# A change to a kernel

A Trainium2 kernel in Tile for eight cores. Each change is traced through the code before it is run; then its result is given, and at the end why.

## The inputs

From the reference program:

~~~python
kernel_name = 'mk_recurrent_d1_jaxref_r8_442af5'
~~~

The reference program's inputs, by name, type and shape, before any split over the cores:

~~~text
L0_attn_x: bfloat16 [2, 1024, 512]
L0_attn_Wq: bfloat16 [512, 512]
L0_attn_Wkv: bfloat16 [512, 256]
L0_attn_Wo: bfloat16 [512, 512]
L0_attn_bo: bfloat16 [512]
L0_ffn_gate_w: bfloat16 [1376, 512]
L0_ffn_up_w: bfloat16 [1376, 512]
L0_ffn_down_w: bfloat16 [512, 1376]
L0_ffn_gate_a: bfloat16 [16, 512]
L0_ffn_gate_b: bfloat16 [1376, 16]
L0_ffn_up_a: bfloat16 [16, 512]
L0_ffn_up_b: bfloat16 [1376, 16]
L0_ffn_down_a: bfloat16 [16, 1376]
L0_ffn_down_b: bfloat16 [512, 16]
~~~

## The kernel

This version passes the check below.

~~~python
from contextlib import ExitStack
import concourse.bass as bass
import concourse.tile as tile
from concourse import mybir
BF = mybir.dt.bfloat16
F16 = mybir.dt.float16
F32 = mybir.dt.float32
ALU = mybir.AluOpType
ACTF = mybir.ActivationFunctionType
PSUM = bass.MemoryType.PSUM
D = 512
HID = 1376
SH = HID // 8
RANK = 16
NT = 11
SBW = 2 * 4 * SH + NT * 64
SHIFT = 320.0
EPS = 1e-5
FFN_FROM = 4
QUOTA = 2048
GROUPS = [list(range(8))]
def input_shard_spec():
    return {}
def hw(t):
    return 128 if t < 10 else HID - 1280
def kernel(tc: tile.TileContext, ins: dict, outs: list) -> None:
    nc = tc.nc
    ins = {k: v[:] for k, v in ins.items()}
    x = ins["L0_attn_x"]
    out = outs[0][:]
    pid = nc.partition_id()
    c = pid % 4
    b = pid // 4
    with (
        tc.tile_pool(name="const", bufs=1) as cp,
        tc.tile_pool(name="work", bufs=2) as wp,
        tc.tile_pool(name="pp", bufs=8) as pp,
        tc.tile_pool(name="ps_s", bufs=3, space=PSUM) as ps_s,
        tc.tile_pool(name="ps_a", bufs=1, space=PSUM) as ps_a,
        tc.tile_pool(name="ps_m", bufs=1, space=PSUM) as ps_m,
        tc.manual_schedule(),
    ):
        ve, ac, gp, pe = nc.vector, nc.scalar, nc.gpsimd, nc.tensor
        xown = cp.tile([128, 2, 512], BF, name="xown")
        xv = x.rearrange("b (t i f) d -> b f i t d", t=2, i=128, f=4)
        nc.sync.dma_start(out=xown[:, 0, :], in_=xv[bass.ds(b, 1), bass.ds(c, 1), :, 0, :])
        ac.dma_start(out=xown[:, 1, :], in_=xv[bass.ds(b, 1), bass.ds(c, 1), :, 1, :])
        wkv = cp.tile([128, 4, 256], BF, name="wkv")
        nc.sync.dma_start(out=wkv[:], in_=ins["L0_attn_Wkv"].rearrange("(k p) n -> p k n", p=128))
        wq = cp.tile([128, 4, 512], BF, name="wq")
        gub = cp.tile([86, 2, 2, 16], BF, name="gub")
        gua = cp.tile([112, 2, 2, 512], BF, name="gua")
        dwa = cp.tile([80, HID], BF, name="dwa")
        db = cp.tile([64, 16], BF, name="db")
        ones_f = cp.tile([128, 128], F32, name="ones_f")
        zz = cp.tile([128, 512], BF, name="zz")
        ve.memset(ones_f[:], 1.0)
        ve.memset(zz[:], 0.0)
        ve.memset(gua[64:96, :, :, :], 0.0)
        wo = cp.tile([128, 4, 512], BF, name="wo")
        bo = cp.tile([1, 512], BF, name="bo")
        def fsl(n):
            return ins[n][bass.ds(pid * SH, SH), :].rearrange("(f p) d -> p f d", p=86)
        for a, n in enumerate(("gate", "up")):
            nc.sync.dma_start(out=gub[:, a, :, :], in_=fsl(f"L0_ffn_{n}_b"))
            nc.sync.dma_start(out=gua[0:86, a, :, :], in_=fsl(f"L0_ffn_{n}_w"))
            nc.sync.dma_start(out=gua[96:112, a, :, :], in_=ins[f"L0_ffn_{n}_a"].unsqueeze(1).to_broadcast([16, 2, 512]))
        nc.sync.dma_start(out=wq[:], in_=ins["L0_attn_Wq"].rearrange("(k p) n -> p k n", p=128))
        nc.sync.dma_start(out=db[:], in_=ins["L0_ffn_down_b"][bass.ds(pid * 64, 64), :])
        for f in range(2):
            for r0, r1, src in (
                (0, 64, ins["L0_ffn_down_w"][bass.ds(pid * 64, 64), :]),
                (64, 80, ins["L0_ffn_down_a"]),
            ):
                nc.sync.dma_start(
                    out=dwa[r0:r1, f * 688 : f * 688 + 688].rearrange("p (r s) -> p r s", r=8),
                    in_=src.rearrange("p (r f s) -> f p r s", r=8, f=2)[f],
                )
        ident_f = cp.tile([128, 128], F32, name="ident_f")
        id16 = cp.tile([128, 128], F16, name="id16")
        idb = cp.tile([128, 128], BF, name="idb")
        rgu = cp.tile([112, 2, 2, 86], BF, name="rgu")
        rdn = cp.tile([80, 64], BF, name="rdn")
        onesb = cp.tile([1, 128], BF, name="onesb")
        epst = cp.tile([128, 1], F32, name="epst")
        rowi = cp.tile([128, 1], F32, name="rowi")
        mrow = cp.tile([128, 4, 32], F32, name="mrow")
        ve.memset(epst[:], EPS)
        gp.affine_select(
            out=ident_f[:], in_=ones_f[:], pattern=[[-1, 128]], compare_op=ALU.is_equal,
            fill=0.0, base=0, channel_multiplier=1,
        )
        for g in range(4):
            gp.iota(
                rowi[32 * g : 32 * g + 32, :], pattern=[[0, 1]], base=0, channel_multiplier=1,
                allow_small_or_imprecise_dtypes=True,
            )
        for g in range(4):
            gp.iota(
                mrow[32 * g : 32 * g + 32, :, :], pattern=[[1, 4], [4, 32]], base=-g, channel_multiplier=-4,
                allow_small_or_imprecise_dtypes=True,
            )
        ve.memset(rgu[64:96, :, :, :], 0.0)
        wkvv = wkv[:].rearrange("p k (h g a e) -> p k h g a e", h=2, g=4, a=2)
        wk2 = cp.tile([128, 4, 4, 2, 16], BF, name="wk2")
        wv2 = cp.tile([128, 4, 2, 4, 16], BF, name="wv2")
        wq2 = cp.tile([128, 4, 4, 4, 2, 16], BF, name="wq2")
        wqv = wq[:].rearrange("p k (g h r e) -> p k h r g e", g=4, h=2, r=4)
        vaug = cp.tile([128, 2, 8, 4, 32], F16, name="vaug")
        vz = vaug[:].rearrange("p b j g e -> p (b j g) e")
        gp.memset(vz[:, :, 16:32], 0.0)
        gp.memset(vz[:, :, 16:17], 1.0)
        tab = cp.tile([128, 2, 5], F32, name="tab")
        sel = cp.tile([128, 2, 5], F32, name="sel")
        m4 = cp.tile([128, 4, 32], BF, name="m4")
        mask = cp.tile([128, 32], BF, name="mask")
        selv = cp.tile([128, 64], F16, name="selv")
        own, nown, e16, qb, qm = ([sel[:, h, i : i + 1] for h in range(2)] for i in range(5))
        half = (b, 1 - b)
        xnT = cp.tile([128, 4, 256], F16, name="xnT")
        kT = [[cp.tile([128, 4, 128], F16, name=f"kT{h}{q}") for q in range(2)] for h in range(2)]
        qT = [[cp.tile([128, 4, 128], F16, name=f"qT{h}{t}") for t in range(2)] for h in range(2)]
        stats = cp.tile([128, 2, 6], F32, name="stats")
        mv = cp.tile([128, 2, 2], F32, name="mv")
        sd = cp.tile([128, 2], F32, name="sd")
        rs = cp.tile([128, 2], F32, name="rs")
        kb = cp.tile([128, 2], F32, name="kb")
        kvs = cp.tile([128, 2, 8, 32], F16, name="kvs")
        kraw = cp.tile([128, 8, 8, 32], F16, name="kraw")
        vraw = cp.tile([128, 8, 8, 32], F16, name="vraw")
        def busy(n):
            pz = ps_m.tile([128, 512], F32, name="pz", tag="m")
            for _ in range(n):
                pe.matmul(pz[:], zz[:, 0:128], zz[:], start=True, stop=True)
        def place_wq():
            for h in range(2):
                for rep in range(4):
                    ve.tensor_copy(wq2[:, :, rep, :, bass.ds(half[h], 1), :].squeeze(3), wqv[:, :, h, rep])
        send = cp.tile([128, SBW], BF, name="send")
        wgu = cp.tile([128, 8, 2, 8, 86], BF, name="wgu")
        wdn = cp.tile([128, 8, NT, 64], BF, name="wdn")
        wguf = wgu[:].rearrange("p a f r s -> p a (f r s)")
        def prep_bt():
            pb = ps_s.tile([128, 4, 86], F32, name="mb", tag="S")
            for a in range(2):
                for f in range(2):
                    pe.matmul(
                        pb[96:112, 2 * a + f, :], gub[:, a, f, :], idb[0:86, 0:86], start=True, stop=True,
                        tile_position=(0, 96),
                    )
            ac.copy(rgu[96:112].rearrange("p a f s -> p (a f) s"), pb[96:112])
        def prep_bd():
            pb = ps_s.tile([128, 64], F32, name="mbd", tag="S")
            pe.matmul(pb[64:80], db[:], idb[0:64, 0:64], start=True, stop=True, tile_position=(0, 64))
            ve.tensor_copy(rdn[64:80], pb[64:80])
        def prep_gu(a, k2):
            pw = ps_s.tile([128, 2, SH], F32, name="mw", tag="S")
            for kk in range(2):
                k = 2 * k2 + kk
                for f in range(2):
                    pe.matmul(
                        pw[:, kk, f * 86 : f * 86 + 86], gua[:, a, f, k * 128 : k * 128 + 128], rgu[:, a, f, :],
                        start=True, stop=True,
                    )
            sv = send[:, 0 : 8 * SH].rearrange("p (f a s) -> p a f s", f=2, a=8)
            ac.copy(sv[:, 4 * a + 2 * k2 : 4 * a + 2 * k2 + 2], pw[:].rearrange("p k (f s) -> p k f s", f=2))
        def prep_dn(t0, t1):
            pd = ps_m.tile([128, 8, 64], F32, name="md", tag="m")
            for t in range(t0, t1):
                m = hw(t)
                pe.matmul(pd[0:m, t - t0, :], dwa[:, 128 * t : 128 * t + m], rdn[:], start=True, stop=True)
            o0 = 8 * SH + t0 * 64
            nfull = min(t1, 10) - t0
            ve.tensor_scalar(
                send[:, o0 : o0 + 64 * nfull], pd[:, 0:nfull, :].rearrange("p t d -> p (t d)"), 0.5, None, op0=ALU.mult
            )
            if t1 == 11:
                ve.tensor_scalar(
                    send[0:96, SBW - 64 : SBW], pd[0:96, 2, :], 0.5, None, op0=ALU.mult
                )
        ve.tensor_copy(id16[:], ident_f[:])
        ve.tensor_copy(idb[:], ident_f[:])
        ve.tensor_copy(selv[:], id16[:, bass.ds(b * 64, 64)])
        for t in range(2):
            ve.bn_stats(stats[:, t, :], xown[:, t, :])
            ve.bn_aggr(mv[:, t, :], stats[:, t, :])
            ac.activation(sd[:, t : t + 1], mv[:, t, 1:2], ACTF.Sqrt, bias=epst[:])
        warm = cp.tile([128, 1], F32, name="warm")
        ac.activation(warm[:], sd[:, 1:2], ACTF.Exp, scale=-1.0)
        xns = []
        for t in range(2):
            ve.reciprocal(rs[:, t : t + 1], sd[:, t : t + 1])
            xn = wp.tile([128, 512], F16, name="xn")
            ve.tensor_scalar(
                xn[:], xown[:, t, :], mv[:, t, 0:1], rs[:, t : t + 1], op0=ALU.subtract, op1=ALU.mult
            )
            xns.append(xn)
        for h in range(2):
            ve.tensor_copy(wk2[:, :, :, bass.ds(half[h], 1), :].squeeze(3), wkvv[:, :, h, :, 0, :])
        pts = []
        busy(10)
        for t in range(2):
            pt = ps_s.tile([128, 4, 128], F16, name="mt", tag="S")
            for k in range(4):
                pe.transpose(pt[:, k, :], xns[t][:, k * 128 : k * 128 + 128], id16[:])
            pts.append(pt)
        ve.tensor_copy(xnT[:, :, 0:128], pts[0][:])
        ac.copy(xnT[:, :, 128:256], pts[1][:])
        for h in range(2):
            ve.tensor_copy(wv2[:, :, h, :, :], wkvv[:, :, h, :, 1, :])
        ve.tensor_copy(rgu[0:86].rearrange("p a f s -> p (a f) s"), idb[0:86, 0:86].unsqueeze(1).to_broadcast([86, 4, 86]))
        ve.tensor_copy(rdn[0:64], idb[0:64, 0:64])
        ve.memset(send[96:128, SBW - 64 : SBW], 0.0)
        prep_bt()
        busy(1)
        ve.tensor_scalar(tab[:, 0, 0:1], rowi[:], 16.0, None, op0=ALU.is_lt)
        ve.tensor_scalar(tab[:, 1, 0:1], rowi[:], 16.0, None, op0=ALU.is_ge)
        ve.tensor_scalar(tab[:, 0, 2:3], rowi[:], 16.0, None, op0=ALU.is_equal)
        ve.tensor_scalar(tab[:, 1, 2:3], rowi[:], 0.0, None, op0=ALU.is_equal)
        ve.tensor_scalar(tab[:, :, 1:2], tab[:, :, 0:1], -1.0, None, op0=ALU.mult)
        ve.tensor_scalar(tab[:, :, 3:4], tab[:, :, 2:3], -SHIFT, None, op0=ALU.mult)
        ve.tensor_scalar(tab[:, :, 4:5], tab[:, :, 2:3], -1.0, 1.0, op0=ALU.mult, op1=ALU.add)
        for h in range(2):
            ve.tensor_copy(sel[:, h : h + 1, :], tab[:, bass.ds(half[h], 1), :])
        place_wq()
        kf = kvs[:].rearrange("p a j s -> p a (j s)")
        pk = []
        for a, w in enumerate((wk2, wv2)):
            p_ = ps_s.tile([128, 256], F32, name="mk", tag="S")
            for k in range(4):
                pe.matmul(
                    p_[:], w[:, k].rearrange("p a b e -> p (a b e)"), xnT[:, k, :], start=k == 0, stop=k == 3,
                )
            pk.append(p_)
        ac.copy(kf[:, 0, :], pk[0][:])
        ac.copy(kf[:, 1, :], pk[1][:])
        for a in range(2):
            for k2 in range(2):
                prep_gu(a, k2)
        prep_bd()
        stack = ExitStack()
        cc = stack.enter_context(
            tc.collective(replica_groups=GROUPS, shared_outs=[kraw[:], vraw[:], wgu[:], wdn[:]], sems=5)
        )
        incs = [
            cc.remote_dma_broadcast_einops(
                dst[:], kvs[:, a], remote_sem=cc.sems[a], repeat="R p j s -> S p j R s"
            )
            for a, dst in enumerate((kraw, vraw))
        ]
        for f in range(2):
            incs.append(cc.remote_dma_broadcast_einops(
                wgu[:, :, f], send[:, 4 * SH * f : 4 * SH * (f + 1)].rearrange("p (a s) -> p a s", a=8),
                remote_sem=cc.sems[2 + f], repeat="R p a s -> S p a R s",
            ))
        for a, dst in enumerate((kraw[:], vraw[:], wgu[:, :, 0], wgu[:, :, 1])):
            cc.wait_inc(cc.sems[a], incs[a], acquire=[dst])
        def send_down():
            inc = cc.remote_dma_broadcast_einops(
                wdn[:], send[:, 8 * SH :].rearrange("p (t d) -> p t d", d=64),
                remote_sem=cc.sems[4], repeat="R p t d -> S p R t d",
            )
            cc.wait_inc(cc.sems[4], inc, acquire=[wdn[:]])
            stack.close()
        qraw = cp.tile([128, 4, 128], F16, name="qraw")
        pqs = []
        def q_mm(t):
            if t == 0:
                pq = ps_s.tile([128, 4, 128], F32, name="mq0", tag="S")
            else:
                pq = ps_m.tile([128, 4, 128], F32, name="mq", tag="m")
            for rep in range(4):
                for k in range(4):
                    pe.matmul(
                        pq[:, rep, :], wq2[:, k, rep].rearrange("p g z e -> p (g z e)"),
                        xnT[:, k, 128 * t : 128 * t + 128], start=k == 0, stop=k == 3,
                    )
                if rep == 1:
                    yield 1024
            if t == 0:
                ac.activation(qT[0][t][:], pq[:], ACTF.Identity, bias=qb[0], scale=qm[0])
                pqs.append(pq)
            else:
                ac.copy(qraw[:], pq[:])
                for h in range(2):
                    gp.tensor_scalar(qT[h][t][:], qraw[:], qm[h], qb[h], op0=ALU.mult, op1=ALU.add)
            yield 1024
        def k_recv(h, q):
            if q == 0:
                ve.tensor_scalar(
                    kb[:, h : h + 1], kraw[:, 0, 4 * h, 0:1], nown[h], e16[h], op0=ALU.mult, op1=ALU.add
                )
            ve.tensor_scalar(
                kT[h][q][:].rearrange("p j (c s) -> p j c s", c=4),
                kraw[:, 4 * q : 4 * q + 4, 4 * h : 4 * h + 4, :], own[h], kb[:, h : h + 1], op0=ALU.mult, op1=ALU.add,
            )
        def v_recv(h, q):
            pv = ps_m.tile([128, 4, 64], F32, name="mvv", tag="m")
            for jj in range(4):
                pe.matmul(
                    pv[:, jj, :], vraw[:, 4 * q + jj, 4 * h : 4 * h + 4, :].rearrange("p c s -> p (c s)"),
                    selv[:], start=True, stop=True,
                )
            ve.tensor_copy(vaug[:, h, 4 * q : 4 * q + 4, :, 0:16], pv[:].rearrange("p j (g e) -> p j g e", g=4))
        pending = []
        hid = cp.tile([128, NT + 1, 256], BF, name="hid")
        g2 = cp.tile([128, 2, 512], F32, name="g2")
        ctxT = [cp.tile([128, 4, 128], BF, name=f"ctx{t}") for t in range(2)]
        def ffn_up():
            for t in range(NT):
                m = hw(t)
                pg = ps_m.tile([128, 2, 256], F32, name="mg", tag="m")
                for a in (1, 0):
                    for k in range(4):
                        pe.matmul(
                            pg[0:m, a, :],
                            wguf[:, 4 * a + k, 128 * t : 128 * t + m], xnT[:, k, :], start=k == 0, stop=k == 3,
                        )
                sb = wp.tile([128, 2, 256], F32, name="sb")
                ve.tensor_copy(sb[0:m], pg[0:m])
                def post(t=t, m=m, sb=sb):
                    th = wp.tile([128, 256], F32, name="th")
                    ac.activation(th[0:m], sb[0:m, 0, :], ACTF.Tanh, scale=0.5)
                    gu = wp.tile([128, 256], F32, name="gu")
                    gp.tensor_tensor(gu[0:m], sb[0:m, 0, :], sb[0:m, 1, :], op=ALU.mult)
                    ve.scalar_tensor_tensor(hid[0:m, t, :], th[0:m], 1.0, gu[0:m], op0=ALU.add, op1=ALU.mult)
                pending.append(post)
                yield 2048
        def ffn_down(t):
            pf = ps_m.tile([128, 512], F32, name="mf", tag="m")
            for u in range(NT):
                m = hw(u)
                pe.matmul(
                    pf[:].rearrange("p (r d) -> p r d", r=8),
                    hid[0:m, u, t * 128 : t * 128 + 128],
                    wdn[0:m, :, u, :],
                    start=u == 0, stop=u == NT - 1,
                )
                if u % 3 == 2:
                    yield 1536
            sb = wp.tile([128, 512], F32, name="sb2")
            ve.tensor_copy(sb[:], pf[:])
            def post():
                th = wp.tile([128, 512], F32, name="th2")
                ac.activation(th[:], sb[:], ACTF.Tanh, scale=0.5)
                ve.scalar_tensor_tensor(g2[:, t, :], th[:], 1.0, sb[:], op0=ALU.add, op1=ALU.mult)
            pending.append(post)
            yield 0
        every = [[cp.tile([128, 8, 256], BF, name=f"every{t}{q}") for q in range(2)] for t in range(2)]
        def wo_mm(t, us, first, last):
            if first:
                pos[t] = ps_m.tile([128, 512], F32, name="mo", tag="m")
                pe.matmul(pos[t][:], onesb[:], bo[:], start=True, stop=False)
            for u in us:
                pe.matmul(pos[t][:], ctxT[t][:, u, :], wo[:, u, :], start=False, stop=last and u == us[-1])
        pos = {}
        def finish(t):
            y = wp.tile([128, 512], F32, name="y")
            yo = wp.tile([128, 512], BF, name="yo")
            with tc.collective(replica_groups=GROUPS, shared_outs=[e[:] for e in every[t]], sems=2) as cc:
                incs = []
                for q in range(2):
                    qs = slice(256 * q, 256 * q + 256)
                    ve.scalar_tensor_tensor(y[:, qs], pos[t][:, qs], 0.5, g2[:, t, qs], op0=ALU.mult, op1=ALU.mult)
                    ve.tensor_tensor(yo[:, qs], y[:, qs], xown[:, t, qs], op=ALU.add)
                    incs.append(cc.remote_dma_broadcast_einops(
                        every[t][q][:], yo[:, qs], remote_sem=cc.sems[q], repeat="R p f -> S p R f"
                    ))
                for q in range(2):
                    cc.wait_inc(cc.sems[q], incs[q], acquire=[every[t][q][:]])
            for q in range(2):
                qs = slice(256 * q, 256 * q + 256)
                for bb in range(2):
                    (nc.sync if bb == 0 or t == 0 else nc.scalar).dma_start(
                        out=out[bb].rearrange("(t i c) d -> t i c d", t=2, i=128, c=4)[t][:, :, qs],
                        in_=every[t][q][:, 4 * bb : 4 * bb + 4, :],
                    )
        def sets_of(t):
            d = 4 * t
            return [[(d, 0, 0)], [(d + 1, 32, 0), (d + 3, 96, 384)], [(d + 2, 64, 0)]] + [[(j, 0, 0)] for j in range(d)]
        sets = [
            (t, h, js, n == 0, n == 2 + 4 * t)
            for t in range(2) for h in range(2) for n, js in enumerate(sets_of(t))
        ]
        Os = {}
        def scores(st):
            t, h, js = st[:3]
            S = [ps_s.tile([128, 2, 512], F32, name="S", tag="S") for _ in range(2)]
            for j, i0, c0 in js:
                n = 128 - i0
                for g in range(4):
                    pe.matmul(
                        S[g // 2][:, g % 2, c0 : c0 + 4 * n].rearrange("p (r n) -> p r n", r=4),
                        kT[h][j // 4][32 * g : 32 * g + 32, j % 4, :],
                        qT[h][t][32 * g : 32 * g + 32, :, i0:128],
                        start=True, stop=True,
                    )
            return S
        def expo(st, S):
            P = pp.tile([128, 2, 512], BF, name="P")
            j, i0, c0 = st[2][-1]
            w = c0 + 4 * (128 - i0)
            ac.activation(P[:, :, 0:w], S[:, :, 0:w], ACTF.Exp, scale=0.25)
            return P
        def masks(st, P):
            t, h, js = st[:3]
            for j, i0, c0 in js:
                n = 128 - i0
                if j >= 4 * t:
                    dv = P[:, :, c0 : c0 + 4 * n].rearrange("p g (r n) -> p g r n", r=4)[:, :, :, 0:32]
                    ve.tensor_tensor(
                        dv, dv, mask[:].unsqueeze(1).unsqueeze(1).to_broadcast([128, 2, 4, 32]), op=ALU.mult
                    )
        def pv(st, Ps):
            t, h, js = st[:3]
            if st[3]:
                Os[t, h] = ps_a.tile([128, 4, 128], F32, name="O", tag="O")
            O = Os[t, h]
            for j, i0, c0 in js:
                n = 128 - i0
                for g in range(4):
                    pe.matmul(
                        O[32 * g : 32 * g + 32, :, i0:128], vaug[:, h, j, g, :],
                        Ps[g // 2][:, g % 2, c0 : c0 + 4 * n].rearrange("p (r n) -> p r n", r=4),
                        start=st[3], stop=st[4], tile_position=(0, 32 * g),
                    )
        def norm(t, h):
            osb = wp.tile([128, 4, 128], BF, name="osb")
            if (t, h) == (1, 1):
                ac.copy(osb[:, 0:2], Os[t, h][:, 0:2])
                ve.tensor_copy(osb[:, 2:4], Os[t, h][:, 2:4])
            else:
                ve.tensor_copy(osb[:], Os[t, h][:])
            yield 0
            tp = ps_a.tile([128, 6, 128], BF, name="tp", tag="O")
            pt, pc = tp[:, 0:4], tp[:, 4:6]
            for r in range(4):
                pe.transpose(pt[:, r, :], osb[:, r, :], idb[:])
            R = wp.tile([128, 4, 4], F32, name="R")
            ptv = pt.rearrange("p r (g e) -> p r g e", g=4)
            ve.reciprocal(R[:], ptv[:, :, :, 16])
            cq = wp.tile([128, 4, 4, 16], BF, name="cq")
            ve.tensor_tensor(
                cq[:].rearrange("p g r e -> p r g e"), ptv[:, :, :, 0:16],
                R[:].unsqueeze(3).to_broadcast([128, 4, 4, 16]), op=ALU.mult,
            )
            yield 512
            for u in range(2):
                pe.transpose(pc[:, u, :], cq[:, 2 * u : 2 * u + 2].rearrange("p g r e -> p (g r e)"), idb[:])
            ve.tensor_copy(ctxT[t][:, 2 * h : 2 * h + 2, :], pc)
            yield 256
        def fill1():
            yield from ffn_up()
            yield from ffn_down(0)
            wo_mm(0, range(2), True, False)
            yield 1536
            wo_mm(0, range(2, 4), False, True)
            finish(0)
            yield 1024
            yield from ffn_down(1)
            wo_mm(1, range(2), True, False)
            yield 1536
        for gl in range(2):
            for h in range(2):
                nc.sync.dma_start(
                    out=wo[64 * gl : 64 * gl + 64, 2 * h : 2 * h + 2, :],
                    in_=ins["L0_attn_Wo"].rearrange("(gp gl h p) d -> gl h p gp d", gp=2, gl=2, h=2, p=64)[gl, h],
                )
        nc.sync.dma_start(out=bo[:], in_=ins["L0_attn_bo"].unsqueeze(0))
        for _ in q_mm(0):
            pass
        ve.tensor_scalar(m4[:], mrow[:], 0.0, None, op0=ALU.is_ge)
        ve.tensor_copy(mask[:].unsqueeze(1), m4[:, bass.ds(c, 1), :])
        ve.memset(onesb[:], 1.0)
        k_recv(0, 0)
        busy(3)
        f1 = fill1()
        def flush():
            for f in pending:
                f()
            pending.clear()
        def fill(n):
            credit[0] += QUOTA
            while credit[0] > 0:
                c_ = next(f1, None)
                if c_ is None:
                    break
                credit[0] -= c_
        credit = [0]
        Q1 = q_mm(1)
        old, newf, nf = None, None, None
        for n, st in enumerate(sets):
            S = scores(st)
            P0 = expo(st, S[0])
            if n == 0:
                ve.tensor_scalar(qT[1][0][:], pqs[0][:], qm[1], qb[1], op0=ALU.mult, op1=ALU.add)
                k_recv(1, 0)
            flush()
            if old is not None:
                for P in old[1]:
                    masks(old[0], P)
            P1 = expo(st, S[1])
            if nf is not None:
                next(nf)
                fill(n)
                next(nf)
            elif n < FFN_FROM + 2:
                busy(2)
            if old is not None:
                pv(*old)
                if old[0][4]:
                    newf = norm(old[0][0], old[0][1])
                    next(newf)
            if n == 0:
                v_recv(0, 0)
                v_recv(1, 0)
            elif n == 1:
                prep_dn(0, 8)
            elif n == 2:
                prep_dn(8, 11)
                send_down()
            elif n == 3:
                for _ in Q1:
                    pass
            elif n == 4:
                k_recv(0, 1)
                v_recv(0, 1)
            elif n == 5:
                k_recv(1, 1)
                v_recv(1, 1)
            if n >= FFN_FROM and nf is None:
                fill(n)
            nf, newf = newf, None
            old = (st, (P0, P1))
        flush()
        pv(*old)
        fin = norm(1, 1)
        next(fin)
        for _ in f1:
            flush()
        flush()
        for _ in fin:
            pass
        wo_mm(1, range(2, 4), False, True)
        finish(1)
~~~

## The check

Each version is built for the chip and then run in the instruction-level simulator with its race detector on. The run must end, and the outputs must be finite and agree with the reference within bounds. A version can fail by a data race, a semaphore race, a deadlock, NaN or inf, wrong values, a read of memory that it has not written, or a refusal by the build. The simulator fills memory that was never written with NaN and refuses most reads of bytes that still belong to an earlier tile. Tile gives a tile its slot at its first write; tiles of one tag take their slots in the order in which the code first writes them, while other ready work may be reordered; a deadlock over slots is found when the kernel is built.

## Change 1, to the kernel above

~~~diff
--- before.py
+++ after.py
@@ -266,7 +266,7 @@
         pqs = []
         def q_mm(t):
             if t == 0:
-                pq = ps_s.tile([128, 4, 128], F32, name="mq0", tag="S")
+                pq = ps_a.tile([128, 4, 128], F32, name="mq0", tag="O")
             else:
                 pq = ps_m.tile([128, 4, 128], F32, name="mq", tag="m")
             for rep in range(4):
@@ -294,15 +294,19 @@
                 kT[h][q][:].rearrange("p j (c s) -> p j c s", c=4),
                 kraw[:, 4 * q : 4 * q + 4, 4 * h : 4 * h + 4, :], own[h], kb[:, h : h + 1], op0=ALU.mult, op1=ALU.add,
             )
-        def v_recv(h, q):
-            pv = ps_m.tile([128, 4, 64], F32, name="mvv", tag="m")
-            for jj in range(4):
-                pe.matmul(
-                    pv[:, jj, :], vraw[:, 4 * q + jj, 4 * h : 4 * h + 4, :].rearrange("p c s -> p (c s)"),
-                    selv[:], start=True, stop=True,
-                )
-            ve.tensor_copy(vaug[:, h, 4 * q : 4 * q + 4, :, 0:16], pv[:].rearrange("p j (g e) -> p j g e", g=4))
-        pending = []
+        def v_recv(q):
+            pv = ps_m.tile([128, 2, 4, 64], F32, name="mvv", tag="m")
+            for h in range(2):
+                for jj in range(4):
+                    pe.matmul(
+                        pv[:, h, jj, :], vraw[:, 4 * q + jj, 4 * h : 4 * h + 4, :].rearrange("p c s -> p (c s)"),
+                        selv[:], start=True, stop=True,
+                    )
+            for h in range(2):
+                ve.tensor_copy(
+                    vaug[:, h, 4 * q : 4 * q + 4, :, 0:16], pv[:, h].rearrange("p j (g e) -> p j g e", g=4)
+                )
+        pending, late = [], []
         hid = cp.tile([128, NT + 1, 256], BF, name="hid")
         g2 = cp.tile([128, 2, 512], F32, name="g2")
         ctxT = [cp.tile([128, 4, 128], BF, name=f"ctx{t}") for t in range(2)]
@@ -323,7 +327,9 @@
                     ac.activation(th[0:m], sb[0:m, 0, :], ACTF.Tanh, scale=0.5)
                     gu = wp.tile([128, 256], F32, name="gu")
                     gp.tensor_tensor(gu[0:m], sb[0:m, 0, :], sb[0:m, 1, :], op=ALU.mult)
-                    ve.scalar_tensor_tensor(hid[0:m, t, :], th[0:m], 1.0, gu[0:m], op0=ALU.add, op1=ALU.mult)
+                    late.append(lambda: ve.scalar_tensor_tensor(
+                        hid[0:m, t, :], th[0:m], 1.0, gu[0:m], op0=ALU.add, op1=ALU.mult
+                    ))
                 pending.append(post)
                 yield 2048
         def ffn_down(t):
@@ -343,7 +349,9 @@
             def post():
                 th = wp.tile([128, 512], F32, name="th2")
                 ac.activation(th[:], sb[:], ACTF.Tanh, scale=0.5)
-                ve.scalar_tensor_tensor(g2[:, t, :], th[:], 1.0, sb[:], op0=ALU.add, op1=ALU.mult)
+                late.append(lambda: ve.scalar_tensor_tensor(
+                    g2[:, t, :], th[:], 1.0, sb[:], op0=ALU.add, op1=ALU.mult
+                ))
             pending.append(post)
             yield 0
         every = [[cp.tile([128, 8, 256], BF, name=f"every{t}{q}") for q in range(2)] for t in range(2)]
@@ -455,6 +463,8 @@
             wo_mm(0, range(2), True, False)
             yield 1536
             wo_mm(0, range(2, 4), False, True)
+            flush(pending)
+            flush(late)
             finish(0)
             yield 1024
             yield from ffn_down(1)
@@ -467,18 +477,18 @@
                     in_=ins["L0_attn_Wo"].rearrange("(gp gl h p) d -> gl h p gp d", gp=2, gl=2, h=2, p=64)[gl, h],
                 )
         nc.sync.dma_start(out=bo[:], in_=ins["L0_attn_bo"].unsqueeze(0))
-        for _ in q_mm(0):
-            pass
+        for t in range(2):
+            for _ in q_mm(t):
+                pass
         ve.tensor_scalar(m4[:], mrow[:], 0.0, None, op0=ALU.is_ge)
         ve.tensor_copy(mask[:].unsqueeze(1), m4[:, bass.ds(c, 1), :])
         ve.memset(onesb[:], 1.0)
         k_recv(0, 0)
-        busy(3)
         f1 = fill1()
-        def flush():
-            for f in pending:
+        def flush(q):
+            for f in q:
                 f()
-            pending.clear()
+            q.clear()
         def fill(n):
             credit[0] += QUOTA
             while credit[0] > 0:
@@ -487,7 +497,6 @@
                     break
                 credit[0] -= c_
         credit = [0]
-        Q1 = q_mm(1)
         old, newf, nf = None, None, None
         for n, st in enumerate(sets):
             S = scores(st)
@@ -495,16 +504,16 @@
             if n == 0:
                 ve.tensor_scalar(qT[1][0][:], pqs[0][:], qm[1], qb[1], op0=ALU.mult, op1=ALU.add)
                 k_recv(1, 0)
-            flush()
             if old is not None:
                 for P in old[1]:
                     masks(old[0], P)
+            flush(pending)
             P1 = expo(st, S[1])
             if nf is not None:
                 next(nf)
                 fill(n)
                 next(nf)
-            elif n < FFN_FROM + 2:
+            elif n < FFN_FROM:
                 busy(2)
             if old is not None:
                 pv(*old)
@@ -512,33 +521,31 @@
                     newf = norm(old[0][0], old[0][1])
                     next(newf)
             if n == 0:
-                v_recv(0, 0)
-                v_recv(1, 0)
+                v_recv(0)
             elif n == 1:
                 prep_dn(0, 8)
             elif n == 2:
                 prep_dn(8, 11)
                 send_down()
             elif n == 3:
-                for _ in Q1:
-                    pass
-            elif n == 4:
                 k_recv(0, 1)
-                v_recv(0, 1)
-            elif n == 5:
                 k_recv(1, 1)
-                v_recv(1, 1)
+                v_recv(1)
             if n >= FFN_FROM and nf is None:
                 fill(n)
+            flush(late)
             nf, newf = newf, None
             old = (st, (P0, P1))
-        flush()
+        flush(pending)
+        flush(late)
         pv(*old)
         fin = norm(1, 1)
         next(fin)
         for _ in f1:
-            flush()
-        flush()
+            flush(pending)
+            flush(late)
+        flush(pending)
+        flush(late)
         for _ in fin:
             pass
         wo_mm(1, range(2, 4), False, True)
~~~

### Trace

1. The diff, in order.
 - `q_mm(0)`: `mq0` moves from `ps_s` tag "S" to `ps_a` tag "O".
 - `v_recv(q)`: one `mvv` tile [128, 2, 4, 64] F32 in `ps_m` tag "m" holds both halves.
 - `late` list: the `hid` write and the `g2` write become lambdas.
 - `fill1`: both lists are flushed before `finish(0)`.
 - `q_mm(1)` runs before the loop; `busy(3)` goes.
 - `flush(q)` takes a list.
 - In the loop, `masks` precedes `flush(pending)`, `busy(2)` stops at n=4, the second receives move to n=3, and `flush(late)` is added at the end.
 - The tail flushes both lists.

2. Is there PSUM room? The largest "S" tile is [128, 2, 512] F32, 4 KiB, so two banks times three slots gives 6. "O" holds `mq0` (4·128·4 = 2048 B), `O` (2048 B) and `tp` (6·128·2 = 1536 B): one bank. `mvv` is 2·4·64·4 = 2048 B: one bank. The total stays 8.

3. Can `mq0` in the single "O" slot block `O`? Its readers are the activation into `qT[0][0]` and, at n=0, `ve.tensor_scalar(qT[1][0][:], pqs[0][:], ...)`. The first `O` write is in `pv(*old)` at n=1, since `old` is None at n=0. That Vector read waits on the `mq0` matmuls and `sel`, neither of which depends on `O`. The slot is free before its next writer, with no cycle. Only t=0 appends to `pqs`, so index 0 is right.

4. `q_mm(1)` early: it reads `wq2` (from `place_wq`, traced earlier) and `xnT`, writes `mq` in "m", and is evacuated by `ac.copy(qraw...)`. GpSimd then reads `qraw`, `qm`, `qb`, all SBUF, so the bar on GpSimd accesses to PSUM is not met here. The next "m" user is `busy(2)` at n=0, which waits on that copy. Could the GpSimd work stand ahead of `send_down` and hold it? It needs only `qraw` and `sel`, both available without the later broadcast. `qT[h][1]` is first read in `scores` at n=6. No loop of waits forms.

5. `v_recv(0)` at n=0: eight matmuls, each `start=True, stop=True`, land at distinct columns of one bank. The Trainium skill's PSUM page says a starting matmul clears written bits over the bank but leaves data, and here nothing accumulates afterwards. So each 64-column result survives. The two copies write `vaug[:, h, 0:4, :, 0:16]`; columns 16 to 31 come from the earlier `gp.memset`. Input `pv[:, h]` is [128, 4, 64], and "p j (g e)" with g=4 gives [128, 4, 4, 16], matching the output. The local name `pv` hides the function only inside `v_recv`. First use is `pv` at n=1: written.

6. Receives at n=3: `kraw` and `vraw` for all eight ranks were acquired by the `wait_inc` lines before the loop. `kb[:, 0:1]` is set by `k_recv(0, 0)` and `kb[:, 1:2]` at n=0, so `k_recv(h, 1)` reads written bytes. The first set with j ≥ 4 is index 6 (sets number 3+3+7+7 = 20, n = 0..19). `mvv` follows `md` of `prep_dn(8, 11)` in "m", whose readers are the `send` copies. Order holds.

7. Do the lambdas bind late? In `ffn_up`, `post(t=t, m=m, sb=sb)` has own defaults, and `th`, `gu` are locals of that call, so each lambda keeps its own t and tiles. In `ffn_down`, `t`, `sb` belong to one generator frame per call, and `th` to one `post`. `flush(pending)` appends to `late`, a different list from the one being iterated. `flush` is defined before `f1` is first advanced.

8. Are `hid` reads emitted before the delayed writes? `QUOTA` is 2048 and each `ffn_up` step yields 2048, so fills n=4..14 emit t=0..10. One fill occurs per iteration, either in the `nf` branch (n=4, 7, 14) or at the end. For t=10: filled at n=14, `post` at n=15, `hid` write after the fill at n=15. `ffn_down(0)`: at n=15 credit 2048 runs u=0..5 (two yields of 1536, credit -1024); n=16, credit 1024, u=6..8 (-512); n=17, credit 1536, u=9,10. `hid[..., 5]` was written at n=10 and `hid[..., 10]` at n=15. A read two iterations after its write.

9. `g2`: at n=17 `ffn_down(0)` ends with yield 0, then `wo_mm(0, range(2))` yields 1536, credit 0. At n=18 `flush(pending)` runs `post`, putting the `g2` lambda in `late`; the fill then does `wo_mm(0, 2..3)`, and `flush(late)` inside `fill1` emits the write before `finish(0)` reads `g2[:, 0, qs]`. Without that line the end-of-iteration flush would be too late; with it, the read is covered. `ctxT[0]` was complete at n=7.

10. The rest of n=18 and the tail: credit 1024 after `finish(0)`, then u=0..2 of `ffn_down(1)`, -512. n=19 gives 1536, u=3..5, 0. In `for _ in f1`, u=6..8, then u=9,10 and yield 0, whereupon both flushes emit `th2` and `g2[:, 1]`; then `wo_mm(1, range(2))`. `finish(1)` comes after all of it, and `wo_mm(1, 2..3)` after `fin` wrote `ctxT[1]`.

11. Slots in `work`, two per tag: `sb` filled at n is read by tanh and `gu` at n+1, before the third `sb` at n+2. `th` and `gu` open and close within one iteration. For `sb2`, the lambda also reads it, at n=18, while the second is first written after the loop. No tag needs three live tiles.

12. Could engine order now cycle? ScalarE per iteration: P0, tanh, P1. The tanh needs `sb`, copied by VectorE in the previous fill. VectorE's delayed product waits on that tanh and `gu`; the tanh waits on P0, hence on `scores(n)`, issued by TensorE before the fill. `scores(n+1)` takes the third "S" slot and the one freed by P0(n). P1(n) needs only S[1](n) and a free P slot among eight, freed by `pv` three iterations earlier. Nothing points backward. `masks` still precedes `pv(*old)` and touches only old P tiles.

13. Removed `busy` calls write only `pz`, which nobody reads.

14. The forecast is a pass. The riskiest new access is `finish(0)` reading `g2[:, 0]`, whose writer is now deferred; `flush(late)` just before `finish(0)` closes it. Residual doubt lies in GpSimd work now placed inside the open collective ahead of `send_down`, whose internals are not printed.

Verdict before the run: it passes the check (chance of passing: 90 in 100).

### Result

The version passed the check.

## Why change 1 passed

A near version read memory that it had not written, or went out of bounds:

~~~text
concourse.bass_interp.WorkerFailure: Worker process crashed during simulation: 1 (exit code 1), 2 (exit code 1), 4 (exit code 1), 5 (exit code 1), 6 (exit code 1), 8 (exit code 1)
Worker 1 raised RuntimeError: Attempt to read data for sbuf tensor g2_325 (id: 60) accessed memory that's uninitialized
(The other workers' errors are in this exception's `raised`, and on stderr.)
~~~

From that version to this one:

~~~diff
--- before.py
+++ after.py
@@ -464,4 +464,6 @@
             yield 1536
             wo_mm(0, range(2, 4), False, True)
+            flush(pending)
+            flush(late)
             finish(0)
             yield 1024
~~~

The weakest place is the read of `g2` in `finish(0)`. Before the change, `post` in `ffn_down` wrote `g2[:, t, :]` itself. Now `post` issues only the Tanh and puts the `g2` write in `late`, which the loop empties at the end of the iteration with `flush(late)`.

The generator `fill1` crosses that gap inside one iteration. `ffn_down(0)` ends at n=17 and leaves its `post` in `pending`. At n=18 `flush(pending)` runs it, so the lambda enters `late`. The `fill(n)` of the same iteration then resumes `fill1` and reaches `finish(0)`, whose `ve.scalar_tensor_tensor(y[:, qs], pos[t][:, qs], 0.5, g2[:, t, qs], ...)` reads `g2[:, 0]`. The `flush(late)` just before `finish(0)` emits the write first. The `flush(pending)` beside it finds an empty list on this path.

The near version lacks exactly those two calls. There the read is issued ahead of its only writer, and the message says so: "Attempt to read data for sbuf tensor g2_325 ... accessed memory that's uninitialized". The deciding rule comes from the code and the message: dependencies follow the order in which instructions are traced, so a later write cannot feed an earlier read. For t=1, the tail's `flush(pending)` and `flush(late)` precede `finish(1)`.

On a chip. No chip run of this version is shown, and a pass in the simulator leaves that open.

The trace in hindsight. The forecast was right. Step 9 decided it: it placed the `g2` lambda in `late` at n=18 and named the flush inside `fill1` as what puts the write before the read. Its claim that the end-of-iteration flush would be too late is what the near version's run shows.

Step 6 is false in "`mvv` follows `md` of `prep_dn(8, 11)` in "m"": at n=3 `nf` is still None and 3 < `FFN_FROM`, so `busy(2)` writes a `pz` tile between them. The reuse stays ordered.

The credit counts of steps 8 to 10 recount correctly. The doubt in step 14, GpSimd work ahead of `send_down` inside the open collective, rested on unprinted internals; the run settles it for the simulator only.

To carry over. When a write is moved from a callback into a second deferred list, step the generator that consumes it by its credits and check that the list is emptied before the read is issued, not merely by the end of that iteration.
